# A change to a kernel

A Trainium2 kernel in raw Bass. Each change is traced through the code before it is run; then its result is given, and at the end why.

## The inputs

From the reference program:

~~~python
kernel_name = 'mk_gnn_preln_d1_gnn_r32_ec85f5'
~~~

The reference program's inputs, by name, type and shape:

~~~text
x: float32 [3125, 32]
src: int32 [103125]
dst: int32 [103125]
edge_attr_32: float32 [103125, 32]
L0_gnn_lin0_w: float32 [32, 32]
L0_gnn_lin0_b: float32 [32]
L0_gnn_en1_w: float32 [128, 32]
L0_gnn_en1_b: float32 [128]
L0_gnn_en2_w: float32 [1024, 128]
L0_gnn_en2_b: float32 [1024]
L0_gnn_conv_bias: float32 [32]
L0_gnn_gru_wih: float32 [96, 32]
L0_gnn_gru_whh: float32 [96, 32]
L0_gnn_gru_bih: float32 [96]
L0_gnn_gru_bhh: float32 [96]
~~~

## The kernel

This version passes the check below. Lines that stand in the diff are not repeated here, as marked.

~~~python
from contextlib import ExitStack
import numpy as np
import concourse.bass as bass
from concourse import mybir
F32 = mybir.dt.float32
I32 = mybir.dt.int32
ALU = mybir.AluOpType
ACT = mybir.ActivationFunctionType
AX = mybir.AxisListType
P = 128
N = 3125
E = 103125
D = 32
K = 128
STEPS = 6
TILES = -(-E // P)
TB = 13
BATCHES = TILES // TB
# ... lines 19 to 24 stand in the diff
NP = N // CH
GROUP = 4
GROUPS = -(-CH // GROUP)
ZERO = BATCHES * ROWS
G_UNITS = -(-TB // 2)
EH_GROUPS = ((0, 4), (4, 7), (7, 10), (10, 13))
LN_EPS = 1e-5
# ... lines 32 to 38 stand in the diff
        def bank(name):
            return ctx.enter_context(nc.psum_tensor(name, [P, 512], F32))
# ... lines 41 to 62 stand in the diff
        agg_a = sb("agg_a", [NP, CH * D])
        agg_b = sb("agg_b", [NP, CH * D])
        gates = sb("gates", [NP, CH, 2 * D])
        cand = sb("cand", [NP, CH, D])
        cand2 = sb("cand2", [NP, CH, D])
        idx_now = [sb(f"idx_now{u}", [P, TB], I32) for u in range(2)]
# ... lines 69 to 83 stand in the diff
        weights_in = sem("weights_in")
        zero_rows = sem("zero_rows")
        consts = sem("consts")
        consts_dve = sem("consts_dve")
        dve_order = sem("dve_order")
        ends_ps = sem("ends_ps")
        std_ready = sem("std_ready")
        mask_ready = sem("mask_ready")
        node_idx = sem("node_idx")
        idx_staged = sem("idx_staged")
# ... lines 94 to 99 stand in the diff
        g_made = sem("g_made")
        xs_made = sem("xs_made")
# ... lines 102 to 110 stand in the diff
        mht_ready = sem("mht_ready")
        gates_made = sem("gates_made")
        rz_ready = sem("rz_ready")
        pre_ready = sem("pre_ready")
        n_ready = sem("n_ready")
        h_ready = sem("h_ready")
        table_out = sem("table_out")
        y_ready = sem("y_ready")
# ... lines 119 to 132 stand in the diff
        ends_f = sb("ends_f", [1, 2 * TILES])
        tid_i = sb("tid_i", [P, TILES], I32)
        node_i = sb("node_i", [NP, CH], I32)
        node_f = sb("node_f", [NP, CH])
        tile_a = sb("tile_a", [NP, CH])
        tile_b = sb("tile_b", [NP, CH])
        first_a = sb("first_a", [NP, CH])
        t0 = sb("t0", [NP, CH])
# ... lines 141 to 150 stand in the diff
            sp.dma_start(w2_sb[:, :, :], w2).then_inc(weights_in, 16)
# ... lines 152 to 179 stand in the diff
        def _(pool):
            pool.memset(zeros[:, :], 0.0).then_inc(consts, 1)
            pool.memset(ident[:, :], 0.0).then_inc(consts, 1)
# ... lines 183 to 201 stand in the diff
                            pool.indirect_dma_start(
# ... lines 203 to 212 stand in the diff
                                agg[:, c * D:(c + 1) * D], None, slot_rows,
# ... lines 214 to 223 stand in the diff
            def transposed(g, done):
                act.wait_ge(mh_made, done + g + 1)
                w = len(group_chunks(g)) * NP
                nc.scalar.copy(mh_t[0:2 * D, g * GROUP * NP:g * GROUP * NP + w], g_ps[g % 2][0:2 * D, 0:w])\
                    .then_inc(mht_ready, 1)
            for g in range(GROUPS):
                transposed(g, 0)
                act.wait_ge(gates_made, g + 1)
                k = len(group_chunks(g))
# ... lines 233 to 258 stand in the diff
                    transposed(g, (s + 1) * GROUPS)
                    act.wait_ge(gates_made, (s + 1) * GROUPS + (g + 1))
                    gp = g_ps[2 + g % 2][0:NP, :].rearrange("p (c f) -> p c f", f=4 * D)
# ... lines 262 to 269 stand in the diff
            def link(ins, base=0):
                order[0] += 1
                ins.then_inc(dve_order, 1)
                dve.wait_ge(dve_order, base + order[0])
# ... lines 274 to 279 stand in the diff
            dve.wait_ge(x_in, 16)
            link(nc.vector.reduce_sum(t0[:, :], x_sb[:, :, :], AX.X))
            link(nc.vector.tensor_scalar(t0[:, :], t0[:, :], 1.0 / D, None, ALU.mult))
            link(nc.vector.tensor_tensor(cand[:, :, :], x_sb[:, :, :], over_d(t0), ALU.subtract))
            link(nc.vector.tensor_tensor(cand2[:, :, :], cand[:, :, :], cand[:, :, :], ALU.mult))
            nc.vector.reduce_sum(stat2[:, :], cand2[:, :, :], AX.X).then_inc(std_ready, 1)
            dve.wait_ge(std_ready, 2)
            link(nc.vector.reciprocal(t1[:, :], stat[:, :]))
            link(nc.vector.tensor_tensor(cand2[:, :, :], cand[:, :, :], over_d(t1), ALU.mult))
            nc.vector.tensor_scalar_max(mh[:, :, 0:D], cand2[:, :, :], 0.0).then_inc(m_ready, GROUPS)
            dve.wait_ge(edges_in, 48)
            link(nc.vector.tensor_copy(ends_f[:, :], ends_i[:, :]))
            nc.vector.tensor_copy(dst_f, dst_i[:, :])
            nc.vector.tensor_copy(nxt_f, nxt_i[:, :])
            dve.wait_ge(ends_ps, 1)
            nc.vector.tensor_copy(first_b[:, 0:TILES // 2], g_ps[0][:, 0:TILES // 2])
# ... lines 296 to 302 stand in the diff
                nc.vector.tensor_single_scalar(mask_tr[:, :, r], dst_f, float(r), ALU.is_equal)\
                    .then_inc(mask_ready, 1)
            dve.wait_ge(mask_ready, SLOTS)
            dve.wait_ge(consts, 5)
            nc.vector.tensor_copy(tile_id, tid_i[:, :])
            link(nc.vector.tensor_copy(node_f[:, :], node_i[:, :]))
            for c in range(CH):
                node = node_f[:, c:c + 1]
                link(nc.vector.tensor_scalar(junk[0:NP, :], last_b[0:NP, :], node, 0.0, ALU.is_lt, ALU.add,
# ... lines 312 to 320 stand in the diff
            link(nc.vector.scalar_tensor_tensor(t1[:, :], tile_a[:, :], float(SLOTS), t1[:, :], ALU.mult, ALU.add))
            link(nc.vector.tensor_scalar(t1[:, :], t1[:, :], float(-ZERO), None, ALU.add))
            link(nc.vector.scalar_tensor_tensor(t1[:, :], t0[:, :], 0.0, t1[:, :], ALU.is_ge, ALU.mult))
            link(nc.vector.tensor_scalar(t1[:, :], t1[:, :], float(ZERO), 0.0, ALU.add, ALU.max))
            link(nc.vector.tensor_scalar(t1[:, :], t1[:, :], float(ZERO), None, ALU.min))
            link(nc.vector.tensor_copy(idx_a[:, :], t1[:, :]))
            link(nc.vector.tensor_scalar(t1[:, :], tile_b[:, :], float(SLOTS), float(-ZERO), ALU.mult, ALU.add))
# ... lines 328 to 333 stand in the diff
                with dve.Fori(0, ITERS) as j:
                    for u in range(2):
                        n = s * BATCHES + j * 2 + u
                        dve.wait_ge(xs_made, n + 1)
                        nc.vector.tensor_copy(mask_now[u][:, :, :].rearrange("p t r -> p (t r)"),
                                              mask[:, bass.ds((j * 2 + u) * ROWS, ROWS)]).then_inc(mask_staged, 1)
                        dve.wait_ge(mask_staged, n + 1)
                        t = 0
                        for h in range(2):
                            k = HALF[h]
                            dve.wait_ge(gathered[u][h], (s * ITERS + j) * (16 * k) + 16 * k)
                            xv = xg[u][:, t * D:(t + k) * D].rearrange("p (t i) -> p t i", i=D)
                            nc.vector.tensor_tensor(
                                xm[u][:, t:t + k, :, :], xv.unsqueeze(3).broadcast_to([P, k, D, SLOTS]),
# ... lines 348 to 358 stand in the diff
                    cs = slice(g * GROUP, g * GROUP + k)
                    fs = slice(g * GROUP * D, (g * GROUP + k) * D)
                    dve.wait_ge(agg_in[g], s * (32 * k) + 32 * k)
                    link(nc.vector.tensor_tensor(agg_a[:, fs], agg_a[:, fs], agg_b[:, fs], ALU.add), base)
                    a3 = agg_a[:, fs].rearrange("p (c d) -> p c d", d=D)
                    link(nc.vector.tensor_tensor(a3, a3, conv_sb[0:NP, :].unsqueeze(1).broadcast_to([NP, k, D]),
                                                 ALU.add), base)
                    nc.vector.tensor_scalar_max(mh[:, cs, 0:D], a3, 0.0).then_inc(m_ready, 1)
                    dve.wait_ge(rz_ready, s * GROUPS + (g + 1))
                    gp = g_ps[2 + g % 2][0:NP, :].rearrange("p (c f) -> p c f", f=4 * D)
                    link(nc.vector.tensor_tensor(cand[:, cs, :], gates[:, cs, 0:D], gp[:, 0:k, 3 * D:4 * D],
                                                 ALU.mult), base)
                    nc.vector.tensor_tensor(cand[:, cs, :], cand[:, cs, :], gp[:, 0:k, 2 * D:3 * D],
                                            ALU.add).then_inc(pre_ready, 1)
                    dve.wait_ge(n_ready, s * GROUPS + (g + 1))
                    link(nc.vector.tensor_tensor(cand[:, cs, :], mh[:, cs, D:2 * D], cand2[:, cs, :],
                                                 ALU.subtract), base)
                    link(nc.vector.tensor_tensor(cand[:, cs, :], cand[:, cs, :], gates[:, cs, D:2 * D],
                                                 ALU.mult), base)
                    nc.vector.tensor_tensor(mh[:, cs, D:2 * D], cand[:, cs, :], cand2[:, cs, :],
                                            ALU.add).then_inc(h_ready, 1)
                assert order[0] == before + per_step
            dve.wait_ge(h_ready, (STEPS + 1) * GROUPS)
            nc.vector.tensor_tensor(mh[:, :, 0:D], x_sb[:, :, :], mh[:, :, D:2 * D], ALU.add).then_inc(y_ready, 1)
        @block.tensor
        def _(pe):
            pe.sem_inc(xs_made, 2)
            pe.sem_inc(eh_made, 4)
            def node_products(g, done, w_sb, m_done):
                pe.wait_ge(m_ready, m_done)
                pe.sem_inc(pe_passed, 1)
                for i, c in enumerate(group_chunks(g)):
                    last = nc.tensor.transpose(g_ps[g % 2][0:2 * D, i * NP:(i + 1) * NP], mh[:, c, :],
                                               ident[0:NP, 0:NP])
                last.then_inc(mh_made, 1)
                pe.wait_ge(mht_ready, done + g + 1)
                for i, c in enumerate(group_chunks(g)):
                    last = nc.tensor.matmul(g_ps[2 + g % 2][0:NP, i * 4 * D:i * 4 * D + w_sb.shape[1]],
# ... lines 397 to 404 stand in the diff
                node_products(g, 0, w_lin_sb, GROUPS)
            pe.wait_ge(h_ready, GROUPS)
            pe.wait_ge(dve_order, 8 + 0)
# ... lines 408 to 467 stand in the diff
    from concourse.bass_utils import run_bass_kernel_spmd
    pad = TILES * P - E
    x, src, dst, attr, w_lin, b_lin, w1, b1, w2, b2, conv_b, wih, whh, bih, bhh = (
        np.asarray(a) for a in (x, src, dst, edge_attr_32, L0_gnn_lin0_w, L0_gnn_lin0_b, L0_gnn_en1_w, L0_gnn_en1_b,
                                L0_gnn_en2_w, L0_gnn_en2_b, L0_gnn_conv_bias, L0_gnn_gru_wih, L0_gnn_gru_whh,
                                L0_gnn_gru_bih, L0_gnn_gru_bhh))
    def zeros(*shape):
        return np.zeros(shape, np.float32)
    src_p = np.concatenate([src, np.full(pad, N, np.int32)])
    dst_p = np.concatenate([dst, np.repeat(dst[-1:], pad)])
    next_p = np.concatenate([dst_p[1:], dst_p[-1:]])
    ends = np.concatenate([dst_p[0::P], dst_p[P - 1::P]])[None, :]
    attr_t = np.concatenate([attr.T, zeros(D, pad)], 1)
    attr_t = np.concatenate([attr_t, np.ones((1, TILES * P), np.float32)], 0)
    attr_t = np.concatenate([attr_t, attr_t[:, 0:TB * P]], 1)
    w_gru = np.concatenate([
        np.concatenate([wih.T, zeros(D, D)], 1),
        np.concatenate([whh.T[:, 0:2 * D], zeros(D, D), whh.T[:, 2 * D:3 * D]], 1),
        np.concatenate([bih, zeros(D)])[None, :],
        np.concatenate([bhh[0:2 * D], zeros(D), bhh[2 * D:3 * D]])[None, :]], 0)
# ... lines 488 to 504 stand in the diff
    args = [nc.dram_tensor(k, v.shape, mybir.dt.from_np(v.dtype), kind="ExternalInput").ap()
            for k, v in arrays.items()]
    out = nc.dram_tensor("out", (N, D), F32, kind="ExternalOutput").ap()
    build(nc, *args, out)
    r = run_bass_kernel_spmd(nc, [arrays], core_ids=[0])
    return r.results[0]["out"]
~~~

## The check

Each version is built for the chip and then run in the instruction-level simulator with its race detector on. The run must end, and the outputs must be finite and agree with the reference within bounds. A version can fail by a data race, a semaphore race, a deadlock, NaN or inf, wrong values, a read of memory that it has not written, or a refusal by the build. The simulator fills memory that was never written with NaN and refuses most reads of bytes that still belong to an earlier tile. The race detector takes semaphore waits and drains, with what follows from them, as order. Queue order serves between TensorE's matmuls and transposes, except in the row-tile case below; on another engine it does not order a compute instruction's write after an earlier compute instruction's read, whatever the distance. It also counts as data races, when nothing orders them, two engines on one PSUM bank and 32-partition quadrant, reads included; two matmuls from different row tiles of one tiling mode into one bank and quadrant; and two Pool instructions in which different Q7 cores both read or both write the same 16 partitions, the cores being counted from each operand's start partition. A wait on an engine's compute instruction covers its earlier compute instructions. Most reads of SBUF or PSUM bytes last written under another tensor's name are refused, padding included.

## Change 1, to the kernel above

~~~diff
--- before.py
+++ after.py
@@ -19,6 +19,7 @@
 ITERS = BATCHES // 2
 SLOTS = 8
 ROWS = TB * SLOTS
+ROWS2 = 2 * ROWS
 HALF = (6, 7)
 TC = SLOTS * D
 CH = 25
@@ -32,7 +33,9 @@
 assert BATCHES * TB == TILES and ITERS * 2 == BATCHES and sum(HALF) == TB and NP * CH == N
 def group_chunks(g):
     return range(g * GROUP, min(CH, g * GROUP + GROUP))
-def build(nc, x, src_t, dst_t, next_t, ends, attr_t, w1, w2, b2, w_gru, w_lin, conv_b, out):
+def chunks(g):
+    return slice(g * GROUP, min(CH, g * GROUP + GROUP))
+def build(nc, x, src_t, dst_t, next_t, ends, attr_t, w1, w2, b2, w_gru, w_lin, conv_b, fold, out):
     with ExitStack() as ctx:
         def sb(name, shape, dt=F32):
             return ctx.enter_context(nc.sbuf_tensor(name, shape, dt))
@@ -41,22 +44,24 @@
         def sem(name):
             return ctx.enter_context(nc.semaphore(name))
         table = nc.dram_tensor("node_table", (N + 1, D), F32, kind="Internal").ap()
-        slot_rows = nc.dram_tensor("slot_rows", (ZERO + 2, D), F32, kind="Internal").ap()
-        w1_sb = sb("w1_sb", [D + 1, K])
+        slot_rows = nc.dram_tensor("slot_rows", (ZERO + 1, D), F32, kind="Internal").ap()
+        w1_sb = sb("w1_sb", [P, K])
         w2_sb = sb("w2_sb", [K, D, D])
-        b2_sb = sb("b2_sb", [D, D])
+        b2_sb = sb("b2_sb", [P, D])
+        fold_sb = sb("fold_sb", [P, D])
         w_gru_sb = sb("w_gru_sb", [2 * D + 2, 4 * D])
         w_lin_sb = sb("w_lin_sb", [2 * D + 2, D])
         conv_row = sb("conv_row", [1, D])
         conv_sb = sb("conv_sb", [P, D])
         ident = sb("ident", [P, P])
         ones_row = sb("ones_row", [1, P])
-        zeros = sb("zeros", [2, D])
+        zeros = sb("zeros", [1, D])
         eps = sb("eps", [P, 1])
-        src_sb = sb("src_sb", [P, TILES], I32)
+        src_sb = sb("src_sb", [P, TILES + 2 * TB], I32)
         mask = sb("mask", [P, TILES * SLOTS])
         idx_a = sb("idx_a", [NP, CH], I32)
         idx_b = sb("idx_b", [NP, CH], I32)
+        iters_needed = sb("iters_needed", [NP, CH], I32)
         x_sb = sb("x_sb", [NP, CH, D])
         mh = sb("mh", [NP, CH, 2 * D])
         mh_t = sb("mh_t", [2 * D + 2, CH * NP])
@@ -69,15 +74,18 @@
         xg = [sb(f"xg{u}", [P, TB * D]) for u in range(2)]
         mask_now = [sb(f"mask_now{u}", [P, TB, SLOTS]) for u in range(2)]
         xm = [sb(f"xm{u}", [P, TB, D, SLOTS]) for u in range(2)]
-        attr = [sb(f"attr{u}", [D + 1, TB * P]) for u in range(2)]
+        attr = [sb(f"attr{u}", [P, TB * P]) for u in range(2)]
         eh = [sb(f"eh{u}", [P, TB * K]) for u in range(2)]
-        g_sb = [sb(f"g_sb{u}", [K, D, TB, SLOTS]) for u in range(2)]
-        xs_t = [sb(f"xs_t{u}", [D, ROWS]) for u in range(2)]
-        slot_sb = [sb(f"slot_sb{u}", [ROWS, D]) for u in range(2)]
+        g_sb = sb("g_sb", [K, D, 2 * TB, SLOTS])
+        xs_t = sb("xs_t", [P, ROWS2])
+        sum_t = sb("sum_t", [P, ROWS2])
+        slot_sb = sb("slot_sb", [ROWS, 2, D])
         eh_ps = [bank(f"eh_ps{i}") for i in range(2)]
         g_ps = [bank(f"g_ps{i}") for i in range(4)]
-        xs_ps = bank("xs_ps")
-        slot_ps = bank("slot_ps")
+        sum_ps = bank("sum_ps")
+        misc_ps = bank("misc_ps")
+        xs_ps = misc_ps[0:D, 0:ROWS2]
+        slot_ps = misc_ps[0:ROWS, ROWS2:ROWS2 + 2 * D]
         x_in = sem("x_in")
         edges_in = sem("edges_in")
         src_in = sem("src_in")
@@ -94,6 +102,7 @@
         gathered = [[sem(f"gathered{u}{h}") for h in range(2)] for u in range(2)]
         mask_staged = sem("mask_staged")
         xm_ready = sem("xm_ready")
+        attr_zero = sem("attr_zero")
         attr_in = [sem(f"attr_in{u}") for u in range(2)]
         eh_made = sem("eh_made")
         eh_ready = sem("eh_ready")
@@ -102,9 +111,11 @@
         g_act = sem("g_act")
         g_dve = sem("g_dve")
         xs_ready = sem("xs_ready")
+        sum_made = sem("sum_made")
+        sum_ready = sem("sum_ready")
         slot_made = sem("slot_made")
         slot_copied = sem("slot_copied")
-        slot_out = [sem(f"slot_out{u}") for u in range(2)]
+        slot_out = sem("slot_out")
         agg_in = [sem(f"agg_in{g}") for g in range(GROUPS)]
         m_ready = sem("m_ready")
         mh_made = sem("mh_made")
@@ -119,14 +130,8 @@
         out_done = sem("out_done")
         pool_passed = sem("pool_passed")
         pe_passed = sem("pe_passed")
-        pre0 = g_sb[0][:, :, :, :].rearrange("p i t r -> p (i t r)")
-        pre1 = g_sb[1][:, :, :, :].rearrange("p i t r -> p (i t r)")
-        dst_f = pre0[:, 0:TILES]
-        nxt_f = pre0[:, TILES:2 * TILES]
-        first_b = pre0[:, 2 * TILES:3 * TILES]
-        last_b = pre1[:, 0:TILES]
-        tile_id = pre1[:, TILES:2 * TILES]
-        junk = pre1[:, 2 * TILES:3 * TILES]
+        pre = g_sb[:, :, :, :].rearrange("p i t r -> p (i t r)")
+        dst_f, nxt_f, first_b, last_b, tile_id, junk = (pre[:, i * TILES:(i + 1) * TILES] for i in range(6))
         dst_i = sb("dst_i", [P, TILES], I32)
         nxt_i = sb("nxt_i", [P, TILES], I32)
         ends_i = sb("ends_i", [1, 2 * TILES], I32)
@@ -141,10 +146,11 @@
         t1 = sb("t1", [NP, CH])
         stat = sb("stat", [NP, CH])
         stat2 = sb("stat2", [NP, CH])
+        iters_f = sb("iters_f", [NP, CH])
         block = ctx.enter_context(nc.Block())
         @block.sync
         def _(sp):
-            sp.dma_start(x_sb[:, :, :], x.rearrange("(p c) d -> p c d", c=CH)).then_inc(x_in, 16)
+            sp.dma_start(x_sb[:, :, :], x.rearrange("(c p) d -> p c d", p=NP)).then_inc(x_in, 16)
             sp.dma_start(src_sb[:, :], src_t).then_inc(src_in, 16)
             sp.dma_start(w_lin_sb[:, :], w_lin).then_inc(weights_in, 16)
             sp.dma_start(w1_sb[:, :], w1).then_inc(weights_in, 16)
@@ -152,28 +158,32 @@
             sp.dma_start(b2_sb[:, :], b2).then_inc(weights_in, 16)
             sp.dma_start(w_gru_sb[:, :], w_gru).then_inc(weights_in, 16)
             sp.dma_start(conv_row[:, :], conv_b).then_inc(weights_in, 16)
+            sp.dma_start(fold_sb[:, :], fold).then_inc(weights_in, 16)
             sp.dma_start(ends_i[:, :], ends).then_inc(edges_in, 16)
             sp.dma_start(dst_i[:, :], dst_t).then_inc(edges_in, 16)
             sp.dma_start(nxt_i[:, :], next_t).then_inc(edges_in, 16)
-            sp.dma_start(attr[0][:, :], attr_t[:, 0:TB * P]).then_inc(attr_in[0], 16)
+            sp.wait_ge(attr_zero, 2)
+            sp.dma_start(attr[0][0:D + 1, :], attr_t[:, 0:TB * P]).then_inc(attr_in[0], 16)
             sp.wait_ge(consts, 1)
             sp.dma_start(table[N:N + 1, :], zeros[0:1, :]).then_inc(table_out, 16)
-            sp.wait_ge(h_ready, GROUPS)
-            sp.dma_start(table[0:N, :].rearrange("(p c) d -> p c d", c=CH), mh[:, :, D:2 * D]).then_inc(table_out, 16)
+            node_rows = table[0:N, :].rearrange("(c p) d -> p c d", p=NP)
+            for g in range(GROUPS):
+                sp.wait_ge(h_ready, g + 1)
+                sp.dma_start(node_rows[:, chunks(g), :], mh[:, chunks(g), D:2 * D]).then_inc(table_out, 16)
             with sp.Fori(0, STEPS) as s:
                 with sp.Fori(0, ITERS) as j:
                     for u in range(2):
                         n = s * BATCHES + j * 2 + u
                         sp.wait_ge(eh_made, n * 4 + 4)
-                        sp.dma_start(attr[1 - u][:, :], attr_t[:, bass.ds((j * 2 + u + 1) * (TB * P), TB * P)])\
+                        sp.dma_start(attr[1 - u][0:D + 1, :], attr_t[:, bass.ds((j * 2 + u + 1) * (TB * P), TB * P)])\
                           .then_inc(attr_in[1 - u], 16)
-                sp.wait_ge(h_ready, (s + 2) * GROUPS)
-                sp.dma_start(table[0:N, :].rearrange("(p c) d -> p c d", c=CH), mh[:, :, D:2 * D])\
-                  .then_inc(table_out, 16)
+                for g in range(GROUPS):
+                    sp.wait_ge(h_ready, (s + 1) * GROUPS + (g + 1))
+                    sp.dma_start(node_rows[:, chunks(g), :], mh[:, chunks(g), D:2 * D]).then_inc(table_out, 16)
             sp.wait_ge(y_ready, 1)
-            sp.dma_start(out.rearrange("(p c) d -> p c d", c=CH), mh[:, :, 0:D]).then_inc(out_done, 16)
+            sp.dma_start(out.rearrange("(c p) d -> p c d", p=NP), mh[:, :, 0:D]).then_inc(out_done, 16)
             sp.wait_ge(out_done, 16)
-            sp.wait_ge(table_out, 16 * (STEPS + 2))
+            sp.wait_ge(table_out, 16 * ((STEPS + 1) * GROUPS + 1))
             sp.wait_ge(attr_in[0], 16 * (STEPS * ITERS + 1))
             sp.wait_ge(attr_in[1], 16 * STEPS * ITERS)
         @block.gpsimd
@@ -183,19 +193,20 @@
             pool.wait_ge(consts, 2)
             pool.affine_select(out=ident[:, :], in_=ident[:, :], compare_op=ALU.not_equal, fill=1.0, base=0,
                                pattern=[[-1, P]], channel_multiplier=1).then_inc(consts, 1)
-            pool.iota(node_i[:, :], pattern=[[1, CH]], base=0, channel_multiplier=CH).then_inc(consts, 1)
+            pool.iota(node_i[:, :], pattern=[[NP, CH]], base=0, channel_multiplier=1).then_inc(consts, 1)
             pool.iota(tid_i[:, :], pattern=[[1, TILES]], base=0, channel_multiplier=0).then_inc(consts, 1)
-            pool.wait_ge(src_in, 16)
+            for u in range(2):
+                pool.memset(attr[u][:, :], 0.0).then_inc(attr_zero, 1)
             pool.wait_ge(node_idx, 1)
+            needed = [pool.value_load(iters_needed[NP - 1:NP, group_chunks(g)[-1]:group_chunks(g)[-1] + 1],
+                                      min_val=0, max_val=ITERS) for g in range(GROUPS)]
             with pool.Fori(0, STEPS) as s:
-                pool.wait_ge(table_out, s * 16 + 32)
+                pool.wait_ge(table_out, s * (16 * GROUPS) + 16 * (GROUPS + 1))
                 pool.sem_inc(pool_passed, 1)
                 with pool.Fori(0, ITERS) as j:
                     for u in range(2):
                         n = s * BATCHES + j * 2 + u
                         pool.wait_ge(xs_made, n + 1)
-                        pool.tensor_copy(idx_now[u][:, :], src_sb[:, bass.ds((j * 2 + u) * TB, TB)])\
-                            .then_inc(idx_staged, 1)
                         pool.wait_ge(idx_staged, n + 1)
                         pool.sem_inc(pool_passed, 1)
                         for t in range(TB):
@@ -203,10 +214,9 @@
                                 xg[u][:, t * D:(t + 1) * D], None, table,
                                 bass.IndirectOffsetOnAxis(ap=idx_now[u][:, t:t + 1], axis=0))\
                                 .then_inc(gathered[u][int(t >= HALF[0])], 16)
-                for u in range(2):
-                    pool.wait_ge(slot_out[u], (s + 1) * (16 * ITERS) + 16)
+                for g in range(GROUPS):
+                    pool.wait_ge(slot_out, (s * ITERS + needed[g]) * 16 + 16)
                     pool.sem_inc(pool_passed, 1)
-                for g in range(GROUPS):
                     for c in group_chunks(g):
                         for agg, idx in ((agg_a, idx_a), (agg_b, idx_b)):
                             pool.indirect_dma_start(
@@ -214,10 +224,8 @@
                                 bass.IndirectOffsetOnAxis(ap=idx[:, c:c + 1], axis=0)).then_inc(agg_in[g], 16)
         @block.scalar
         def _(act):
-            act.sem_inc(slot_copied, 1)
             act.wait_ge(consts, 1)
-            for u in range(2):
-                act.dma_start(slot_rows[ZERO + u:ZERO + u + 1, :], zeros[u:u + 1, :]).then_inc(slot_out[u], 16)
+            act.dma_start(slot_rows[ZERO:ZERO + 1, :], zeros[:, :]).then_inc(slot_out, 16)
             act.wait_ge(std_ready, 1)
             nc.scalar.activation(stat[:, :], stat2[:, :], ACT.Sqrt, bias=eps[0:NP, :], scale=1.0 / D)\
                 .then_inc(std_ready, 1)
@@ -233,26 +241,33 @@
                 nc.scalar.activation(mh[:, g * GROUP:g * GROUP + k, D:2 * D],
                                      g_ps[2 + g % 2][0:NP, :].rearrange("p (c f) -> p c f", f=4 * D)[:, 0:k, 0:D],
                                      ACT.Relu).then_inc(h_ready, 1)
-            def relu(n, v):
-                for g, (a, b) in enumerate(EH_GROUPS):
+            def relu(n, v, groups):
+                for a, b in groups:
+                    g = EH_GROUPS.index((a, b))
                     act.wait_ge(eh_made, n * 4 + (4 + g + 1))
                     nc.scalar.activation(eh[v][:, a * K:b * K], eh_ps[g % 2][:, 0:(b - a) * K], ACT.Relu)\
                         .then_inc(eh_ready, 1)
-            relu(0, 0)
+            relu(0, 0, EH_GROUPS)
             with act.Fori(0, STEPS) as s:
                 with act.Fori(0, ITERS) as j:
                     for u in range(2):
                         n = s * BATCHES + j * 2 + u
                         for q in range(0, G_UNITS, 2):
                             act.wait_ge(g_made, n * G_UNITS + (q + 1))
-                            g_copy(nc.scalar.copy, g_sb[u], g_ps, q).then_inc(g_act, 1)
-                        relu(n + 1, 1 - u)
-                        act.wait_ge(slot_made, n + 1)
-                        act.wait_ge(slot_out[u], (s * ITERS + j) * 16 + 16)
-                        nc.scalar.copy(slot_sb[u][:, :], slot_ps[0:ROWS, 0:D]).then_inc(slot_copied, 1)
-                        act.wait_ge(slot_copied, n + 2)
-                        act.dma_start(slot_rows[bass.ds((j * 2 + u) * ROWS, ROWS), :], slot_sb[u][:, :])\
-                           .then_inc(slot_out[u], 16)
+                            g_copy(nc.scalar.copy, g_sb, g_ps, u, q).then_inc(g_act, 1)
+                        if u == 0:
+                            relu(n + 1, 1 - u, EH_GROUPS)
+                    m = s * ITERS + j
+                    relu(n + 1, 0, EH_GROUPS[:2])
+                    act.wait_ge(sum_made, m + 1)
+                    nc.scalar.copy(sum_t[:, :], sum_ps[:, 0:ROWS2]).then_inc(sum_ready, 1)
+                    relu(n + 1, 0, EH_GROUPS[2:])
+                    act.wait_ge(slot_made, m + 1)
+                    act.wait_ge(slot_out, m * 16 + 16)
+                    nc.scalar.copy(slot_sb[:, :, :].rearrange("p u d -> p (u d)"), slot_ps).then_inc(slot_copied, 1)
+                    act.wait_ge(slot_copied, m + 1)
+                    act.dma_start(slot_rows[bass.ds(j * ROWS2, ROWS2), :].rearrange("(u p) d -> p u d", u=2),
+                                  slot_sb[:, :, :]).then_inc(slot_out, 16)
                 for g in range(GROUPS):
                     k = len(group_chunks(g))
                     cs = slice(g * GROUP, g * GROUP + k)
@@ -262,8 +277,7 @@
                     nc.scalar.activation(gates[:, cs, :], gp[:, 0:k, 0:2 * D], ACT.Sigmoid).then_inc(rz_ready, 1)
                     act.wait_ge(pre_ready, s * GROUPS + (g + 1))
                     nc.scalar.activation(cand2[:, cs, :], cand[:, cs, :], ACT.Tanh).then_inc(n_ready, 1)
-            for u in range(2):
-                act.wait_ge(slot_out[u], 16 * (STEPS * ITERS + 1))
+            act.wait_ge(slot_out, 16 * (STEPS * ITERS + 1))
         @block.vector
         def _(dve):
             order = [0]
@@ -274,6 +288,7 @@
             nc.vector.memset(ones_row[:, :], 1.0).then_inc(consts_dve, 1)
             nc.vector.memset(eps[:, :], LN_EPS).then_inc(consts_dve, 1)
             nc.vector.memset(mh_t[2 * D:2 * D + 2, :], 1.0).then_inc(consts_dve, 1)
+            nc.vector.memset(xs_t[:, :], 0.0).then_inc(consts_dve, 1)
             link(nc.vector.memset(mh[:, :, :], 0.0))
             def over_d(a):
                 return a[:, :].unsqueeze(2).broadcast_to([NP, CH, D])
@@ -296,7 +311,7 @@
             nc.vector.tensor_copy(first_b[:, TILES // 2:TILES], g_ps[1][:, 0:TILES // 2])
             nc.vector.tensor_copy(last_b[:, 0:TILES // 2], g_ps[2][:, 0:TILES // 2])
             nc.vector.tensor_copy(last_b[:, TILES // 2:TILES], g_ps[3][:, 0:TILES // 2])
-            link(nc.vector.tensor_copy(conv_sb[:, :], xs_ps[:, 0:D]))
+            link(nc.vector.tensor_copy(conv_sb[:, :], sum_ps[:, 0:D]))
             link(nc.vector.tensor_tensor(dst_f, dst_f, first_b, ALU.subtract))
             mask_tr = mask[:, :].rearrange("p (t r) -> p t r", r=SLOTS)
             for r in range(SLOTS):
@@ -312,9 +327,12 @@
                                              accum_out=tile_a[:, c:c + 1]))
                 link(nc.vector.tensor_scalar(junk[0:NP, :], first_b[0:NP, :], node, 0.0, ALU.is_le, ALU.add,
                                              accum_out=tile_b[:, c:c + 1]))
+                link(nc.vector.tensor_scalar(junk[0:NP, 0:ITERS], first_b[0:NP, 0:TILES:2 * TB], node, 0.0, ALU.is_le,
+                                             ALU.add, accum_out=iters_f[:, c:c + 1]))
                 link(nc.vector.scalar_tensor_tensor(junk[0:NP, :], tile_id[0:NP, :], tile_a[:, c:c + 1],
                                                     first_b[0:NP, :], ALU.is_equal, ALU.mult,
                                                     accum_out=first_a[:, c:c + 1]))
+            nc.vector.tensor_copy(iters_needed[:, :], iters_f[:, :])
             link(nc.vector.tensor_scalar(tile_b[:, :], tile_b[:, :], -1.0, None, ALU.add))
             link(nc.vector.tensor_tensor(t0[:, :], tile_b[:, :], tile_a[:, :], ALU.subtract))
             link(nc.vector.tensor_tensor(t1[:, :], node_f[:, :], first_a[:, :], ALU.subtract))
@@ -328,6 +346,9 @@
             link(nc.vector.scalar_tensor_tensor(t1[:, :], t0[:, :], 1.0, t1[:, :], ALU.is_equal, ALU.mult))
             link(nc.vector.tensor_scalar(t1[:, :], t1[:, :], float(ZERO), None, ALU.add))
             nc.vector.tensor_copy(idx_b[:, :], t1[:, :]).then_inc(node_idx, 1)
+            dve.wait_ge(src_in, 16)
+            for u in range(2):
+                nc.vector.tensor_copy(idx_now[u][:, :], src_sb[:, u * TB:(u + 1) * TB]).then_inc(idx_staged, 1)
             before = order[0]
             per_step = 5 * GROUPS
             with dve.Fori(0, STEPS) as s:
@@ -348,11 +369,13 @@
                                 mask_now[u][:, t:t + k, :].unsqueeze(2).broadcast_to([P, k, D, SLOTS]),
                                 ALU.mult).then_inc(xm_ready, 1)
                             t += k
+                        nc.vector.tensor_copy(idx_now[u][:, :], src_sb[:, bass.ds((j * 2 + u + 2) * TB, TB)])\
+                            .then_inc(idx_staged, 1)
                         for q in range(1, G_UNITS, 2):
                             dve.wait_ge(g_made, n * G_UNITS + (q + 1))
-                            g_copy(nc.vector.tensor_copy, g_sb[u], g_ps, q).then_inc(g_dve, 1)
+                            g_copy(nc.vector.tensor_copy, g_sb, g_ps, u, q).then_inc(g_dve, 1)
                         dve.wait_ge(xs_made, n + 3)
-                        nc.vector.tensor_copy(xs_t[u][:, :], xs_ps[0:D, 0:ROWS]).then_inc(xs_ready, 1)
+                        nc.vector.tensor_copy(xs_t[0:D, u * ROWS:(u + 1) * ROWS], xs_ps[:, u * ROWS:(u + 1) * ROWS]).then_inc(xs_ready, 1)
                 base = s * per_step
                 for g in range(GROUPS):
                     k = len(group_chunks(g))
@@ -397,8 +420,8 @@
                                             mh_t[:, c * NP:(c + 1) * NP], w_sb[:, :], start=True, stop=True)
                 last.then_inc(gates_made, 1)
             pe.wait_ge(consts, 3)
-            pe.wait_ge(consts_dve, 3)
-            pe.wait_ge(weights_in, 96)
+            pe.wait_ge(consts_dve, 4)
+            pe.wait_ge(weights_in, 112)
             for g in range(GROUPS):
                 if g >= 2:
                     pe.wait_ge(h_ready, g - 1)
@@ -408,60 +431,74 @@
             for i in range(4):
                 nc.tensor.matmul(g_ps[i][:, 0:TILES // 2], ones_row[:, :],
                                  ends_f[:, i * (TILES // 2):(i + 1) * (TILES // 2)], start=True, stop=True)
-            nc.tensor.matmul(xs_ps[:, 0:D], ones_row[:, :], conv_row[:, :], start=True, stop=True)\
+            nc.tensor.matmul(sum_ps[:, 0:D], ones_row[:, :], conv_row[:, :], start=True, stop=True)\
                 .then_inc(ends_ps, 1)
-            def edge_network(n, v, uses):
+            def edge_network(n, v, uses, groups):
                 pe.wait_ge(attr_in[v], uses)
-                for g, (a, b) in enumerate(EH_GROUPS):
+                for a, b in groups:
+                    g = EH_GROUPS.index((a, b))
                     if g >= 2:
                         pe.wait_ge(eh_ready, n * 4 + (g - 1))
                     for t in range(a, b):
                         last = nc.tensor.matmul(eh_ps[g % 2][:, (t - a) * K:(t - a + 1) * K],
                                                 attr[v][:, t * P:(t + 1) * P], w1_sb[:, :], start=True, stop=True)
                     last.then_inc(eh_made, 1)
-            edge_network(0, 0, 16)
+            edge_network(0, 0, 16, EH_GROUPS)
             with pe.Fori(0, STEPS) as s:
                 with pe.Fori(0, ITERS) as j:
                     for u in range(2):
                         n = s * BATCHES + j * 2 + u
                         pe.wait_ge(eh_ready, n * 4 + 4)
                         for q in range(G_UNITS):
-                            if 2 * q in (0, HALF[0]):
-                                pe.wait_ge(xm_ready, n * 2 + (1 if q == 0 else 2))
+                            if q == 0:
+                                pe.wait_ge(xm_ready, n * 2 + 1)
+                            if 2 * q == HALF[0]:
+                                pe.wait_ge(xm_ready, n * 2 + 2)
+                                for t in range(TB):
+                                    last = nc.tensor.matmul(xs_ps[:, u * ROWS + t * SLOTS:u * ROWS + (t + 1) * SLOTS],
+                                                            xg[u][:, t * D:(t + 1) * D], mask_now[u][:, t, :],
+                                                            start=True, stop=True)
+                                last.then_inc(xs_made, 1)
                             if q >= 4:
                                 if q % 2:
                                     pe.wait_ge(g_dve, n * 3 + (q - 4 + 1) // 2)
                                 else:
                                     pe.wait_ge(g_act, n * 4 + ((q - 4) // 2 + 1))
+                            elif u == 1:
+                                pe.wait_ge(g_dve if q % 2 else g_act, n * (3 if q % 2 else 4))
                             for t in range(2 * q, min(2 * q + 2, TB)):
                                 last = nc.tensor.matmul(
                                     g_ps[q % 4][:, (t % 2) * TC:(t % 2 + 1) * TC], eh[u][:, t * K:(t + 1) * K],
                                     xm[u][:, t, :, :].rearrange("p i r -> p (i r)"), start=True, stop=True)
                             last.then_inc(g_made, 1)
-                        for t in range(TB):
-                            last = nc.tensor.matmul(xs_ps[0:D, t * SLOTS:(t + 1) * SLOTS],
-                                                    xg[u][:, t * D:(t + 1) * D], mask_now[u][:, t, :],
-                                                    start=True, stop=True)
-                        last.then_inc(xs_made, 1)
-                        edge_network(n + 1, 1 - u, (s * ITERS + j) * 16 + 16 * (u + 1))
-                        pe.wait_ge(g_act, n * 4 + 4)
-                        pe.wait_ge(g_dve, n * 3 + 3)
-                        pe.wait_ge(xs_ready, n + 1)
-                        pe.wait_ge(slot_copied, n + 1)
-                        for i in range(D):
-                            nc.tensor.matmul(slot_ps[0:ROWS, 0:D],
-                                             g_sb[u][:, i, :, :].rearrange("k t r -> k (t r)"), w2_sb[:, i, :],
-                                             start=(i == 0), stop=False)
-                        nc.tensor.matmul(slot_ps[0:ROWS, 0:D], xs_t[u][:, :], b2_sb[:, :],
-                                         start=False, stop=True).then_inc(slot_made, 1)
+                        if u == 0:
+                            edge_network(n + 1, 1, (s * ITERS + j) * 16 + 16, EH_GROUPS)
+                    m = s * ITERS + j
+                    edge_network(n + 1, 0, m * 16 + 32, EH_GROUPS[:2])
+                    pe.wait_ge(g_act, n * 4 + 4)
+                    pe.wait_ge(g_dve, n * 3 + 3)
+                    pe.wait_ge(xs_ready, n + 1)
+                    for i in range(D):
+                        q = i % 4
+                        nc.tensor.matmul(sum_ps[q * D:(q + 1) * D, 0:ROWS2], w2_sb[:, i, :],
+                                         g_sb[:, i, :, :].rearrange("k t r -> k (t r)"),
+                                         start=(i < 4), stop=(i >= D - 4 and q > 0), tile_position=(0, q * D))
+                    nc.tensor.matmul(sum_ps[0:D, 0:ROWS2], b2_sb[:, :], xs_t[:, :], start=False, stop=True,
+                                     tile_position=(0, 0)).then_inc(sum_made, 1)
+                    edge_network(n + 1, 0, m * 16 + 32, EH_GROUPS[2:])
+                    pe.wait_ge(sum_ready, m + 1)
+                    for u in range(2):
+                        last = nc.tensor.matmul(slot_ps[:, u * D:(u + 1) * D], sum_t[:, u * ROWS:(u + 1) * ROWS],
+                                                fold_sb[:, :], start=True, stop=True)
+                    last.then_inc(slot_made, 1)
                 for g in range(GROUPS):
                     if g >= 2:
                         pe.wait_ge(pre_ready, s * GROUPS + (g - 1))
                     node_products(g, (s + 1) * GROUPS, w_gru_sb, (s + 1) * GROUPS + (g + 1))
-def g_copy(copy, g_sb, g_ps, q):
+def g_copy(copy, g_sb, g_ps, u, q):
     k = min(2, TB - 2 * q)
-    return copy(g_sb[:, :, 2 * q:2 * q + k, :],
-                g_ps[q % 4][:, 0:k * TC].rearrange("k (t i r) -> k i t r", i=D, r=SLOTS))
+    t = u * TB + 2 * q
+    return copy(g_sb[:, :, t:t + k, :], g_ps[q % 4][:, 0:k * TC].rearrange("k (t i r) -> k i t r", i=D, r=SLOTS))
 def kernel(x, src, dst, edge_attr_32, L0_gnn_lin0_w, L0_gnn_lin0_b, L0_gnn_en1_w, L0_gnn_en1_b, L0_gnn_en2_w,
            L0_gnn_en2_b, L0_gnn_conv_bias, L0_gnn_gru_wih, L0_gnn_gru_whh, L0_gnn_gru_bih, L0_gnn_gru_bhh):
     import concourse.bacc as bacc
@@ -488,17 +525,18 @@
     w_lin_t = np.concatenate([w_lin.T, zeros(D, D), b_lin[None, :], zeros(1, D)], 0)
     arrays = {
         "x_in": x,
-        "src_t": src_p.reshape(TILES, P).T,
+        "src_t": np.concatenate([src_p, src_p[0:2 * TB * P]]).reshape(TILES + 2 * TB, P).T,
         "dst_t": dst_p.reshape(TILES, P).T,
         "next_t": next_p.reshape(TILES, P).T,
         "ends": ends,
         "attr_t": attr_t,
-        "w1_t": np.concatenate([w1.T, b1[None, :]], 0),
+        "w1_t": np.concatenate([w1.T, b1[None, :], zeros(P - D - 1, K)], 0),
         "w2_t": w2.reshape(D, D, K).transpose(2, 0, 1),
-        "b2_t": b2.reshape(D, D),
+        "b2_t": np.concatenate([b2.reshape(D, D), zeros(P - D, D)], 0),
         "w_gru_t": w_gru,
         "w_lin_t": w_lin_t,
         "conv_b": conv_b[None, :],
+        "fold": np.tile(np.eye(D, dtype=np.float32), (P // D, 1)),
     }
     arrays = {k: np.ascontiguousarray(v) for k, v in arrays.items()}
     nc = bacc.Bacc("TRN2", target_bir_lowering=False, num_devices=1)
~~~

### Trace

1. The hunks in order.
 - Constants and signature: `ROWS2 = 208`, `chunks(g)`, a `fold` argument.
 - Buffers: `slot_rows` has one zero row; `w1_sb`, `b2_sb`, `attr` and `xs_t` have 128 partitions; `g_sb` is single, [128, 32, 26, 8], and so is `slot_sb`, [104, 2, 32]; `sum_t`, `fold_sb`, `iters_needed` and `iters_f` are added.
 - PSUM: `sum_ps`, and `misc_ps` holding `xs_ps` (columns 0-207) and `slot_ps` (208-271).
 - Semaphores `attr_zero`, `sum_made`, `sum_ready`; one `slot_out`.
 - sync: node order (c p), table stores per group, attr loads after the zeroing.
 - Pool: `value_load`, waits on `needed[g]`, index staging moved to vector.
 - scalar: `sum_t` and one slot store per iteration.
 - vector: `iters_f`, `idx_now`, `xs_t` halves.
 - tensor: xs products earlier, four column tiles into `sum_ps`, fold product.
 - Host arrays padded.

2. Sizes. TILES = ceil(103125/128) = 806, BATCHES = 62, ITERS = 31, NP = 125, GROUPS = 7, ZERO = 62*104 = 6448. `pre` has 32*26*8 = 6656 columns; six slices of 806 take 4836. `g_sb` was two of 32*13*8*4 = 13312 bytes, now one of 26624, so no growth. The other additions are under 4 KiB: `sum_t` 832, `xs_t` unchanged in total, `src_sb` +104, `fold_sb` 128, `iters` 200. `slot_sb` is unchanged at 256. PSUM: 2+4+1+1 = 8 banks, as before.

3. Does each new matmul have legal shapes? `sum_ps[q*32:(q+1)*32, 0:208]` has stationary `w2_sb[:, i, :]` [128, 32] and moving [128, 208], with position (0, 32q). `g_sb[:, i, :, :]` is 26*8 contiguous. `b2_sb` [128, 32] with `xs_t` [128, 208] matches a K of 128. The fold has stationary `sum_t[:, 104]`, moving [128, 32], output 104x32. The `attr` product contracts 128 with `w1_sb` of 128 rows. All row tiles of these start at row 0 with 128 rows. The xs product is K=128, M=32, output partitions 0-31. No pair differs in row tile, so the column tiles in one bank are permitted.

4. Accumulation bits in `sum_ps`. For i = 0..3, start=True in quadrants 0..3, each clearing its own quadrant (the Trainium skill's PSUM page gives the zero region as bank times quadrants written). Later i add. The b2 product adds to quadrant 0 with start=False; for q=0 stop is False at i=28. Groups in different quadrants are independent. In `misc_ps`, `start=True` on xs or slot clears bits only, and no accumulation occurs there, so data stays.

5. Collisions in `misc_ps`. Tensor writes xs (quadrant 0) while vector reads xs and scalar reads slot columns (all quadrants 0-3). Trace iteration m.
 - u=0: xs written at q=3 (2*3 = 6 = HALF[0]), `xs_made` to n+3. Vector waits `xs_made >= n+3` and copies columns 0-103, `xs_ready` n+1.
 - u=1: tensor writes xs columns 104-207 after `xm_ready` (n+1)*2+2. Vector's xm products for batch n+1 come after its xs copy of batch n in program order, and a wait on an engine's compute instruction covers its earlier compute instructions. That orders the u=0 read before the u=1 write.
 - u=1 vector read, then slot write: tensor waits `xs_ready n+1` before the sum products, so the slot write follows.
 - Slot write, scalar read: `slot_made m+1`. Next xs write, in iteration m+1 u=0, after `xm_ready`: is the scalar slot copy ordered before it? At m+1 u=0 tensor waits `eh_ready >= n*4+4` for its batch. That count includes relu groups 2 and 3 of `relu(n+1, 0, EH_GROUPS[2:])`, which scalar issues before the slot copy. So `eh_ready` does not cover the copy.
 - Other waits before the xs write: q=0..2 have u=0, q<4, so none on `g_act`. `xm_ready` is vector's. Vector waits `xs_made n+1`, `mask_staged`, `gathered`. None comes from scalar's slot copy.

6. So is there any path from slot copy m to the xs write of m+1? Tensor issues fold, `slot_made`, then waits `eh_ready` (already scalar's groups 2, 3), then `xm_ready`, g products q=0..2, and xs at q=3. `xm_ready` n*2+2 for the first batch of m+1 needs vector's second half, needing `gathered[0][1]`, which needs Pool waiting `xs_made` and `idx_staged`; `xs_made n+1` for even n needs the xs of n-2 only. Pool waits nothing on `slot_out` inside the loop. `g_act` waits start at q=4, after the xs block. The q order: the xs block at q == 3 precedes the `q >= 4` waits. Scalar's g_copy for q=0 of m+1 follows the slot copy in program order, but tensor waits for it only at q=4.

7. `slot_copied` is now waited only by scalar itself (`act.wait_ge(slot_copied, m + 1)`); tensor's old `pe.wait_ge(slot_copied, n + 1)` is removed. The scalar copy also waits `slot_out >= m*16+16`, the previous store. So the copy may be delayed while tensor writes xs in bank `misc_ps`, quadrant 0. Scalar reads `slot_ps` partitions 0-103, quadrant 0 included.

8. Could vector's read of `xs_ps` also meet the scalar read? Vector's copy at m+1 u=0 waits `xs_made`, also unordered with the slot copy: the same bank and quadrant, reads against reads, which the check counts. At the last trip of a step, the next step's path goes through the node stage: Pool waits `slot_out`, so that crossing is ordered by aggregates. Middle trips m=0 to m=1 within a step are not.

9. Is the slot write of m+1 after the slot read of m? `sum_ready m+2` comes from scalar after the copy, so this closes. `sum_ps` rewritten at m+1: `g_act n*4+4` of m+1 follows scalar's `sum_t` copy; this closes. `sum_t` overwritten at m+1 after fold m: scalar waited `slot_made m+1` first; closed.

10. `g_sb` overwritten at m+1 u=0 while sum products of m read it: scalar's copy follows its `sum_made` wait. Vector's q=1 copy waits `g_made` of m+1, issued by tensor after the sum products; closed. `xs_t` likewise through `xs_made`. g banks at u=0, q<4 are covered by the `g_act` and `g_dve` waits before the sums.

11. `slot_out` as one counter: zero row 16, then each store is issued after waiting the former total, so prefixes are exact. `needed[g]` counts pairs whose first tile start is at most the group's last node, and sorted edges make that enough. `iters_needed` is copied without its own increment, but the later `node_idx` on vector covers it; after the linked accumulators, `iters_f` is complete. `table_out` sums 16 for the row plus 112 per step = `16*(GROUPS+1)`; matches. `idx_now` overwritten after `gathered` for both halves; closed.

12. Forecast: ranking, the unordered pair on `misc_ps` quadrant 0 between scalar's `slot_ps` copy and the next trip's xs matmuls (and vector's xs read) stands on every schedule as a missing order, since the detector works from waits. The other places close. A data race is the forecast.

Verdict before the run: it fails with a data race (chance of passing: 10 in 100).

### Result

The version failed with a data race.

~~~text
PsumBankConflict: PSUM bank conflict (core 0): PE WRITE(misc_ps) and the earlier Activation READ(misc_ps) both use PSUM bank 7, partitions 0-31, and nothing orders them: the earlier instruction is Activation instruction #38 and engine PE is only synchronized with Activation instructions through #37.
Prior Instruction I-712 : ACT TensorCopy wait:S[slot_out]>=R[Activation_tmp_709] out=[dt.float32@slot_sb_set:[[64, 104], [1, 64]]] in=[dt.float32@misc_ps_set+208:[[512, 104], [1, 64]]]  update:S[slot_copied]++1
Current Instruction I-1551 :  PE Matmult wait:S[xm_ready]>=R[PE_tmp_1548] out=[dt.float32@misc_ps_set:[[512, 32], [1, 8]]] in=[dt.float32@mask_now0_set:[[104, 128], [1, 8]], dt.float32@xg0_set:[[416, 128], [1, 32]]] start_tensor_calc=True stop_tensor_calc=True tile_size=(128, 32) tile_position=(0, 0) 
~~~

## Trying a fix

Steps 5 to 7 found this fault. PE I-1551 is the first xs product of the next trip, behind `xm_ready`. Activation I-712, instruction #38, is the `slot_ps` copy in bank 7; PE is synchronized only through #37. PE needs the previous trip's `slot_copied` count before xs at `u == 0`, which also orders step 8's vector read.

~~~diff
--- before.py
+++ after.py
@@ -455,4 +455,6 @@
                             if 2 * q == HALF[0]:
                                 pe.wait_ge(xm_ready, n * 2 + 2)
+                                if u == 0:
+                                    pe.wait_ge(slot_copied, s * ITERS + j)
                                 for t in range(TB):
                                     last = nc.tensor.matmul(xs_ps[:, u * ROWS + t * SLOTS:u * ROWS + (t + 1) * SLOTS],
~~~

At trip m, m earlier slot copies exist, so the wait count is exact and is zero at the first trip. Copy m-1 needs only fold products already issued and an earlier store, so no cycle forms. The next increment follows `slot_made` of trip m, hence the wait. Vector reads xs after `xs_made`, which follows the wait too. The remaining risk is a second fault among the buffers, counts or `value_load` waits, hidden by the early stop; their chains appear closed. Chance of passing: 85 in 100.

The patched version passed the check.

The run confirms that the `slot_copied` wait closes the reported pair; the patched version was not run on a chip, and `value_load` was not tested alone. It is a cure. "which also orders step 8's vector read" adds nothing needed: that read was already ordered through the `g_act` wait at q=4. Given up is the overlap of the slot copy with xs and the q=3 products; moving xs behind that wait would also do.

## Why change 1 failed

Disjoint columns do not separate two engines in one bank and quadrant, and a wait covers an engine only up to the instruction that raised the count. Before the change, xs and slot had separate banks, which protected these accesses.

A chip can be harmed: the Trainium skill's PSUM page reports an error and wrong reads when two engines overlap there, even at disjoint columns. Whether they overlap in a given run is not shown.

The trace in hindsight. The forecast was right. Step 6 decided it, and steps 5 and 7 hold with it. One claim is false: step 8 calls vector's xs read at m+1, u=0 unordered with the slot copy, and the forecast repeats it. Before that read vector waits on `g_made` for q=5, which tensor raises after its q=4 wait on `g_act`; that wait covers scalar's q=0 copy of trip m+1 and so the slot copy before it. The failure left part of the closures in steps 9 to 11 untested; the patched version passed with those lines unchanged, which agrees with them but tests none alone.

To carry over. When a change packs two PSUM results into one bank, list every engine that reads or writes either one, and find, for each pair of accesses by two different engines whose 32-partition quadrants overlap, the wait that orders it, within a trip and into the loop's next trip; disjoint columns give no protection, and a wait on an engine covers only instructions up to the one that raised the count.
